# Vector-engine half-drop search in the FFN phase: keys taken from the SiLU output, up-product moved later, first pair peeled

A Trainium2 kernel in raw Bass, reviewed for correctness before it was run.

## The reference

~~~python
import numpy as np
import jax
import jax.numpy as jnp
def _softmax(x, axis=-1):
    return jax.nn.softmax(x, axis=axis)
def _gelu(x):
    return jax.nn.gelu(x, approximate=True)
def _silu(x):
    return jax.nn.silu(x)
def _sigmoid(x):
    return jax.nn.sigmoid(x)
def _layernorm(x, axis=-1, eps=1e-05):
    m = jnp.mean(x, axis=axis, keepdims=True)
    v = jnp.var(x, axis=axis, keepdims=True)
    return (x - m) / jnp.sqrt(v + eps)
def _scatter_add(tgt, idx, src, axis=0):
    return tgt.at[idx].add(src)
def _segment_sum(src, seg, n):
    return jax.ops.segment_sum(src, seg, n)
kernel_name = 'mk_adaln_attn_ffn_d1_seqx_r8_79da38'
def setup_inputs(seed: int=0):
    np.random.seed(seed)
    _w = jnp.asarray
    def _rec_inputs():
        import jax
        import jax.numpy as jnp
        _rk = jax.random.key(seed)
        x = -0.0005207 + 1.001 * jax.random.normal(jax.random.fold_in(_rk, 1), (8, 128, 512), jnp.float32)
        _lenS = 128 - jax.random.randint(jax.random.fold_in(_rk, 7), (8,), 0, max(1, 128 // 4) + 1, jnp.int32)
        _lenS2 = 128 - jax.random.randint(jax.random.fold_in(_rk, 8), (8,), 0, max(1, 128 // 4) + 1, jnp.int32)
        itok_Bx16_0_63 = jax.random.randint(jax.random.fold_in(_rk, 11), (8, 16), 0, 64, jnp.int32)
        itok_B_207_1644 = jax.random.randint(jax.random.fold_in(_rk, 12), (8,), 207, 1645, jnp.int32)
        itok_B_1_14 = jax.random.randint(jax.random.fold_in(_rk, 13), (8,), 1, 15, jnp.int32)
        return (x, itok_Bx16_0_63, itok_B_207_1644, itok_B_1_14)
    x, itok_Bx16_0_63, itok_B_207_1644, itok_B_1_14 = _rec_inputs()
    def _L0_cond_setup():
        import jax, jax.numpy as jnp
        import numpy as np
        B, S, HID = (4, 128, 512)
        D, HQ, HK = (128, 32, 8)
        PAGES, PSIZE, NPP = (64, 32, 16)
        THETA = 10000.0
        EPS = 1e-06
        SCALE = 1.0 / float(np.sqrt(D))
        def _rmsnorm(t, w):
            var = jnp.mean(t * t, axis=-1, keepdims=True)
            return t * jax.lax.rsqrt(var + EPS) * w
        def _rope(t, pos):
            inv_freq = 1.0 / THETA ** (jnp.arange(0, D, 2, dtype=jnp.float32) / D)
            freqs = pos[..., None].astype(jnp.float32) * inv_freq
            cos = jnp.cos(freqs)[:, :, None, :]
            sin = jnp.sin(freqs)[:, :, None, :]
            t1, t2 = (t[..., :D // 2], t[..., D // 2:])
            return jnp.concatenate([t1 * cos - t2 * sin, t2 * cos + t1 * sin], axis=-1)
        key = jax.random.key(seed)
        ks = jax.random.split(key, 10)
        x = jax.random.normal(ks[0], (B, S, HID), jnp.float32)
        Wq = jax.random.normal(ks[1], (HQ * D, HID), jnp.float32) * 0.02
        Wk = jax.random.normal(ks[2], (HK * D, HID), jnp.float32) * 0.02
        Wv = jax.random.normal(ks[3], (HK * D, HID), jnp.float32) * 0.02
        Wo = jax.random.normal(ks[4], (HID, HQ * D), jnp.float32) * 0.02
        q_norm_w = jax.random.uniform(ks[5], (D,), jnp.float32)
        k_norm_w = jax.random.uniform(ks[6], (D,), jnp.float32)
        k_cache = jax.random.normal(ks[7], (PAGES, PSIZE, HK, D), jnp.float32)
        v_cache = jax.random.normal(ks[8], (PAGES, PSIZE, HK, D), jnp.float32)
        block_table = jnp.arange(B * NPP, dtype=jnp.int32).reshape(B, NPP)
        cache_seqlens = jax.random.randint(ks[9], (B,), 0, 475).astype(jnp.int32)
        return dict(x=x, Wq=Wq, Wk=Wk, Wv=Wv, Wo=Wo, q_norm_w=q_norm_w, k_norm_w=k_norm_w, k_cache=k_cache, v_cache=v_cache, block_table=block_table, cache_seqlens=cache_seqlens)
    _L0_cond_all = _L0_cond_setup()
    _L0_cond_in = {k: v for k, v in _L0_cond_all.items() if k in ('Wq', 'Wk', 'Wv', 'Wo', 'q_norm_w', 'k_norm_w', 'k_cache', 'v_cache')}
    del _L0_cond_all
    def _L0_attn_setup():
        import jax, jax.numpy as jnp
        import numpy as np
        K_FACTOR = 0.5
        key = jax.random.key(seed)
        k1, k2, k3, k4 = jax.random.split(key, 4)
        B, S, H, I = (1, 256, 512, 1376)
        x = jax.random.normal(k1, (B, S, H), dtype=jnp.float32)
        w_gate = jax.random.normal(k2, (I, H), dtype=jnp.float32) * 0.02
        w_up = jax.random.normal(k3, (I, H), dtype=jnp.float32) * 0.02
        w_down = jax.random.normal(k4, (H, I), dtype=jnp.float32) * 0.02
        return {'x': x, 'w_gate': w_gate, 'w_up': w_up, 'w_down': w_down}
    _L0_attn_all = _L0_attn_setup()
    _L0_attn_in = {k: v for k, v in _L0_attn_all.items() if k in ('w_gate', 'w_up', 'w_down')}
    del _L0_attn_all
    def _L0_cond2_setup():
        import jax, jax.numpy as jnp
        import numpy as np
        B, S, D_IN = (8, 256, 512)
        A, D_OUT = (16, 512)
        key = jax.random.key(seed)
        k1, k2, k3 = jax.random.split(key, 3)
        x = jax.random.normal(k1, (B, S, D_IN), dtype=jnp.float32)
        weight = jax.random.normal(k2, (A, D_OUT, D_IN), dtype=jnp.float32) * 0.02
        adapter_ids = jax.random.randint(k3, (B,), 0, A, dtype=jnp.int64)
        return {'x': x, 'weight': weight, 'adapter_ids': adapter_ids}
    _L0_cond2_all = _L0_cond2_setup()
    _L0_cond2_in = {k: v for k, v in _L0_cond2_all.items() if k in ('weight',)}
    del _L0_cond2_all
    def _L0_ffn_setup():
        import jax, jax.numpy as jnp
        import numpy as np
        OUT_FEATURES = 512
        IN_FEATURES = 512
        def _unpack_int4_symmetric(packed, n_values):
            high = packed >> 4 & 15
            low = packed & 15
            interleaved = jnp.stack([high, low], axis=-1).reshape(-1)[:n_values]
            return interleaved.astype(jnp.float32) - 8.0
        key = jax.random.key(seed)
        k1, k2, k3, k4, k5 = jax.random.split(key, 5)
        x = jax.random.normal(k1, (4, 256, IN_FEATURES), dtype=jnp.float32)
        packed_w = jax.random.randint(k2, (OUT_FEATURES * IN_FEATURES // 2,), 0, 32, dtype=jnp.int32)
        packed_b = jax.random.randint(k3, (OUT_FEATURES // 2,), 0, 32, dtype=jnp.int32)
        scale_w = jax.random.uniform(k4, (), dtype=jnp.float32) * 0.01 + 0.0001
        scale_b = jax.random.uniform(k5, (), dtype=jnp.float32) * 0.01 + 0.0001
        return {'x': x, 'packed_w': packed_w, 'packed_b': packed_b, 'scale_w': scale_w, 'scale_b': scale_b}
    _L0_ffn_all = _L0_ffn_setup()
    _L0_ffn_in = {k: v for k, v in _L0_ffn_all.items() if k in ('packed_w', 'packed_b', 'scale_w', 'scale_b')}
    del _L0_ffn_all
    return {'x': x, 'itok_Bx16_0_63': itok_Bx16_0_63, 'itok_B_207_1644': itok_B_207_1644, 'itok_B_1_14': itok_B_1_14, 'L0_cond_Wq': _L0_cond_in['Wq'], 'L0_cond_Wk': _L0_cond_in['Wk'], 'L0_cond_Wv': _L0_cond_in['Wv'], 'L0_cond_Wo': _L0_cond_in['Wo'], 'L0_cond_q_norm_w': _L0_cond_in['q_norm_w'], 'L0_cond_k_norm_w': _L0_cond_in['k_norm_w'], 'L0_cond_k_cache': _L0_cond_in['k_cache'], 'L0_cond_v_cache': _L0_cond_in['v_cache'], 'L0_attn_w_gate': _L0_attn_in['w_gate'], 'L0_attn_w_up': _L0_attn_in['w_up'], 'L0_attn_w_down': _L0_attn_in['w_down'], 'L0_cond2_weight': _L0_cond2_in['weight'], 'L0_ffn_packed_w': _L0_ffn_in['packed_w'], 'L0_ffn_packed_b': _L0_ffn_in['packed_b'], 'L0_ffn_scale_w': _L0_ffn_in['scale_w'], 'L0_ffn_scale_b': _L0_ffn_in['scale_b']}
def reference(x, itok_Bx16_0_63, itok_B_207_1644, itok_B_1_14, L0_cond_Wq, L0_cond_Wk, L0_cond_Wv, L0_cond_Wo, L0_cond_q_norm_w, L0_cond_k_norm_w, L0_cond_k_cache, L0_cond_v_cache, L0_attn_w_gate, L0_attn_w_up, L0_attn_w_down, L0_cond2_weight, L0_ffn_packed_w, L0_ffn_packed_b, L0_ffn_scale_w, L0_ffn_scale_b):
    import jax
    import jax.numpy as jnp
    def _L0_cond_ref(x, Wq, Wk, Wv, Wo, q_norm_w, k_norm_w, k_cache, v_cache, block_table, cache_seqlens):
        import jax, jax.numpy as jnp
        import numpy as np
        B, S, HID = (4, 128, 512)
        D, HQ, HK = (128, 32, 8)
        PAGES, PSIZE, NPP = (64, 32, 16)
        THETA = 10000.0
        EPS = 1e-06
        SCALE = 1.0 / float(np.sqrt(D))
        def _rmsnorm(t, w):
            var = jnp.mean(t * t, axis=-1, keepdims=True)
            return t * jax.lax.rsqrt(var + EPS) * w
        def _rope(t, pos):
            inv_freq = 1.0 / THETA ** (jnp.arange(0, D, 2, dtype=jnp.float32) / D)
            freqs = pos[..., None].astype(jnp.float32) * inv_freq
            cos = jnp.cos(freqs)[:, :, None, :]
            sin = jnp.sin(freqs)[:, :, None, :]
            t1, t2 = (t[..., :D // 2], t[..., D // 2:])
            return jnp.concatenate([t1 * cos - t2 * sin, t2 * cos + t1 * sin], axis=-1)
        bsz, seqlen, _ = x.shape
        q = jnp.einsum('bsd,ed->bse', x, Wq).reshape(bsz, seqlen, HQ, D)
        k = jnp.einsum('bsd,ed->bse', x, Wk).reshape(bsz, seqlen, HK, D)
        v = jnp.einsum('bsd,ed->bse', x, Wv).reshape(bsz, seqlen, HK, D)
        q = _rmsnorm(q, q_norm_w)
        k = _rmsnorm(k, k_norm_w)
        pos = cache_seqlens[:, None] + jnp.arange(seqlen)[None, :]
        q = _rope(q, pos)
        k = _rope(k, pos)
        L = NPP * PSIZE
        kc = k_cache[block_table].reshape(bsz, L, HK, D)
        vc = v_cache[block_table].reshape(bsz, L, HK, D)
        k_all = jnp.concatenate([kc, k], axis=1)
        v_all = jnp.concatenate([vc, v], axis=1)
        valid_c = jnp.arange(L)[None, :] < cache_seqlens[:, None]
        valid = jnp.concatenate([valid_c, jnp.ones((bsz, seqlen), dtype=bool)], axis=1)
        rep = HQ // HK
        k_all = jnp.repeat(k_all, rep, axis=2)
        v_all = jnp.repeat(v_all, rep, axis=2)
        scores = jnp.einsum('bqhd,bkhd->bhqk', q, k_all) * SCALE
        scores = jnp.where(valid[:, None, None, :], scores, -1e+30)
        probs = jax.nn.softmax(scores, axis=-1)
        o = jnp.einsum('bhqk,bkhd->bqhd', probs, v_all)
        o = o.reshape(bsz, seqlen, HQ * D)
        return jnp.einsum('bse,de->bsd', o, Wo)
    def _L0_attn_ref(x, w_gate, w_up, w_down):
        import jax, jax.numpy as jnp
        import numpy as np
        K_FACTOR = 0.5
        s = jax.nn.silu(jnp.einsum('bsh,ih->bsi', x, w_gate))
        B, S, I = s.shape
        k = int(K_FACTOR * I)
        _, idx = jax.lax.top_k(-jnp.abs(s), k)
        flat = s.reshape(B * S, I)
        rows = jnp.arange(B * S)[:, None]
        flat = flat.at[rows, idx.reshape(B * S, k)].set(0.0)
        s = flat.reshape(B, S, I)
        s = s * jnp.einsum('bsh,ih->bsi', x, w_up)
        return jnp.einsum('bsi,hi->bsh', s, w_down)
    def _L0_cond2_ref(x, weight, adapter_ids):
        import jax, jax.numpy as jnp
        import numpy as np
        B, S, D_IN = (8, 256, 512)
        A, D_OUT = (16, 512)
        w = weight[adapter_ids]
        return jnp.einsum('bij,bkj->bik', x, w)
    def _L0_ffn_ref(x, packed_w, packed_b, scale_w, scale_b):
        import jax, jax.numpy as jnp
        import numpy as np
        OUT_FEATURES = 512
        IN_FEATURES = 512
        def _unpack_int4_symmetric(packed, n_values):
            high = packed >> 4 & 15
            low = packed & 15
            interleaved = jnp.stack([high, low], axis=-1).reshape(-1)[:n_values]
            return interleaved.astype(jnp.float32) - 8.0
        qw = _unpack_int4_symmetric(packed_w, OUT_FEATURES * IN_FEATURES)
        W = (scale_w * qw).reshape(OUT_FEATURES, IN_FEATURES)
        qb = _unpack_int4_symmetric(packed_b, OUT_FEATURES)
        b = scale_b * qb
        return jnp.einsum('bsi,oi->bso', x, W) + b
    x = x + _L0_attn_ref(_L0_cond_ref(x, L0_cond_Wq, L0_cond_Wk, L0_cond_Wv, L0_cond_Wo, L0_cond_q_norm_w, L0_cond_k_norm_w, L0_cond_k_cache, L0_cond_v_cache, itok_Bx16_0_63, itok_B_207_1644), L0_attn_w_gate, L0_attn_w_up, L0_attn_w_down)
    x = x + _L0_ffn_ref(_L0_cond2_ref(x, L0_cond2_weight, itok_B_1_14), L0_ffn_packed_w, L0_ffn_packed_b, L0_ffn_scale_w, L0_ffn_scale_b)
    return x
_drawn_inputs = setup_inputs
def setup_inputs(seed=0):
    import zlib
    import numpy as np
    out = dict(_drawn_inputs(seed))
    spreads = {}
    factors = {}
    for name, (base, spread) in spreads.items():
        noise = np.random.default_rng([zlib.crc32(name.encode()), seed]).standard_normal(out[name].shape)
        drawn = base * np.exp(spread * noise) if base else spread * noise
        out[name] = jnp.asarray(drawn.astype(out[name].dtype))
    for name, factor in factors.items():
        out[name] = (out[name] * factor).astype(out[name].dtype)
    return out
~~~

## The kernel before

This version passed the check below.

Parts that the change does not touch are left out, as marked.

~~~python
from contextlib import ExitStack
import concourse.bass as bass
from concourse import mybir
F32 = mybir.dt.float32
F32R = mybir.dt.float32r
BF16 = mybir.dt.bfloat16
I32 = mybir.dt.int32
U32 = mybir.dt.uint32
U16 = mybir.dt.uint16
ALU = mybir.AluOpType
ACT = mybir.ActivationFunctionType
P = 128
B, S, DM = 8, 128, 512
D, HQ, HK = 128, 32, 8
REP = HQ // HK
PAGES, PSIZE, NPP = 64, 32, 16
L = NPP * PSIZE
KEYS = L + S
HALF = KEYS // 2
NK = DM // P
NC = L // P
NJ = KEYS // P
GQ = REP * D
GW = GQ + 2 * D
STEPS = HK * B
EPS = 1e-6
SOFTMAX_SCALE = float(D) ** -0.5
NEG = -1e30
FI = 1376
DROP = FI // 2
FCH = [(i * P, min(P, FI - i * P)) for i in range((FI + P - 1) // P)]
BANKS3 = [(0, 512), (512, 512), (1024, FI - 1024)]
ROUND = 1.5 * 2.0 ** 23
TWO_PI = (6.28125, 0.0019350051879882812, 3.0199157663446503e-07)
PI = 3.141592653589793
Q_CALLS = 3
W_PIECES = [(slice(0, 2), slice(0, GQ)), (slice(2, NK), slice(0, GQ)), (slice(0, NK), slice(GQ, GW))]
WO_HALVES = [slice(0, REP // 2), slice(REP // 2, REP)]
ALL_BANKS = range(len(BANKS3))
LAST_BANK = len(BANKS3) - 1
UNPACKED = 7
TOP = 16
SORT_LINKS, DESCENT_LINKS = 7, 2 + (1 + 3 * 16) + 1
PLAIN_LINKS, TIE_LINKS = 0, 4
LINKS = (1 + 1 + 3 * 15) + 4 + DESCENT_LINKS + 1 + TIE_LINKS
FLAGS = 3 + 5
WU_ON_DVE = 3
UP_AT = 8
FIRST = 3
SINES_READY = 10
TABLES_READY = SINES_READY + 1
MASK_READY = TABLES_READY + 1
PI_IN = 3.1415925
C_ID, C_INV, C_PART, C_LANE, C_RANK = 0, 128, 192, 193, 194
C_KEY = C_RANK + TOP
C_ALL = C_KEY + L
WG_AT = {STEPS - 3: (0, 1), STEPS - 2: (2,), STEPS - 1: (3,)}
def live(s):
    return not isinstance(s, int) or 0 <= s < STEPS
def wait(eng, sem, n):
    if not isinstance(n, int) or n > 0:
        eng.wait_ge(sem, n)
def at_most(n):
    return min(n, STEPS) if isinstance(n, int) else n
def aligned(at):
    return -(-at // 32) * 32
def product3(pe, out, left, right, start, stop):
    pe.matmul(out, left[0], right[0], start=start, stop=False)
    pe.matmul(out, left[0], right[1], start=False, stop=False)
    return pe.matmul(out, left[1], right[0], start=False, stop=stop)
def adaln_attn_ffn(nc, xt, xn, lens, pages, ids, wqkv, wo, qw, kw, kc, vc, wg, wu, wd, wa, pw, pb, scales,
                   consts, out):
    with ExitStack() as whole:
        def semaphore(name):
            return whole.enter_context(nc.semaphore(name))
        def tensors(stack):
            return lambda name, shape, dt=F32: stack.enter_context(nc.sbuf_tensor(name, shape, dt))
# ... lines 78 to 81 left out
        const_in = semaphore("const_in")
        table_in = semaphore("table_in")
        x0_in = semaphore("x0_in")
        xt_in = semaphore("xt_in")
        w0_in = [semaphore(f"w0_in{n}") for n in range(3)]
        w_in = semaphore("w_in")
        wo_in = semaphore("wo_in")
        k_in = [semaphore(f"k_in{n}") for n in range(2)]
        v_in = [semaphore(f"v_in{n}") for n in range(2)]
        xt_hi_done = semaphore("xt_hi_done")
        x0_lo_done = semaphore("x0_lo_done")
        xt_lo_done = semaphore("xt_lo_done")
        w_hi_done = [semaphore(f"w_hi_done{n}") for n in range(3)]
        w_lo_done = [semaphore(f"w_lo_done{n}") for n in range(3)]
        wo_hi_done = semaphore("wo_hi_done")
        wo_lo_done = [semaphore(f"wo_lo_done{n}") for n in range(2)]
        setup_dve = semaphore("setup_dve")
        setup_pool = semaphore("setup_pool")
        sines_done = semaphore("sines_done")
        held = semaphore("held")
        idx_ready = semaphore("idx_ready")
        q_chunks = semaphore("q_chunks")
        kv_projected = semaphore("kv_projected")
        q_copied = semaphore("q_copied")
        kv_copied = semaphore("kv_copied")
        squares_done = semaphore("squares_done")
        eps_added = semaphore("eps_added")
        rstd_done = semaphore("rstd_done")
        ropeq_parts = semaphore("ropeq_parts")
        ropek_parts = semaphore("ropek_parts")
        ropeq_done = semaphore("ropeq_done")
        ropek_done = semaphore("ropek_done")
        kc_turned = semaphore("kc_turned")
        q_turned = semaphore("q_turned")
        kn_turned = semaphore("kn_turned")
        kc_hi_done = semaphore("kc_hi_done")
        q_hi_done = semaphore("q_hi_done")
        kn_hi_done = semaphore("kn_hi_done")
        kc_lo_done = semaphore("kc_lo_done")
        q_lo_done = semaphore("q_lo_done")
        kn_lo_done = semaphore("kn_lo_done")
        scored = [semaphore(f"scored{h}") for h in range(REP)]
        max_done = [semaphore(f"max_done{h}") for h in range(REP)]
        shift_done = [semaphore(f"shift_done{h}") for h in range(REP)]
        exp_done = [semaphore(f"exp_done{h}") for h in range(REP)]
        recip_done = semaphore("recip_done")
        probs_done = semaphore("probs_done")
        p_turned = [semaphore(f"p_turned{j}") for j in range(NJ)]
        p_hi_done = [semaphore(f"p_hi_done{j}") for j in range(NJ)]
        p_lo_done = [semaphore(f"p_lo_done{j}") for j in range(NJ)]
        v_hi_done = semaphore("v_hi_done")
        v_lo_done = semaphore("v_lo_done")
        valued = semaphore("valued")
        o_hi_done = semaphore("o_hi_done")
        o_lo_done = semaphore("o_lo_done")
        o_projected = semaphore("o_projected")
        acc_added = semaphore("acc_added")
        wg_in = semaphore("wg_in")
        wg_hi_done = semaphore("wg_hi_done")
        wg_lo_done = semaphore("wg_lo_done")
# ... lines 142 to 145 left out
        with ExitStack() as phase1:
            sb = tensors(phase1)
            ps = lambda name, n: phase1.enter_context(nc.psum_tensor(name, [P, n], F32))
# ... lines 149 to 206 left out
            with nc.Block() as block:
# ... lines 208 to 234 left out
                def _(pool):
# ... lines 236 to 252 left out
                    def gather_k(s, b, g):
                        if b == 0 and not (isinstance(g, int) and g == 0):
                            hold([(place, s // 2 * (NC * 16)) for place in k_in + v_in])
                            pool.tensor_scalar(idx[:, :], idx[:, :], 1.0, None, ALU.add).then_inc(idx_ready, 1)
                        hold([(idx_ready, g + 1), (kc_turned, s - 1)])
                        for c in range(NC):
# ... lines 259 to 303 left out
                def _(pe):
# ... lines 305 to 343 left out
                    def scores(s, heads):
# ... lines 345 to 347 left out
                        for h in heads:
                            wait(pe, max_done[(h + 2) % REP], s if h < 2 else s + 1)
                            for a in range(2):
                                last = product3(pe, score_ps[h % 2][:, 512 * a:512 * a + HALF],
# ... lines 352 to 434 left out
                def _(act):
                    def split_w(g, n):
# ... lines 437 to 441 left out
                        if n < 2:
                            wait(act, q_chunks, g * (B * Q_CALLS) - (0 if n else Q_CALLS - 1))
                        else:
                            wait(act, kv_projected, g * B)
# ... lines 446 to 770 left out
        small_in = semaphore("small_in")
        wu_in = semaphore("wu_in")
        wd_in = semaphore("wd_in")
        wa_in = semaphore("wa_in")
        xn_in = semaphore("xn_in")
        out_done = semaphore("out_done")
        wu_hi_done = semaphore("wu_hi_done")
        wu_lo_done = semaphore("wu_lo_done")
        unpacked = semaphore("unpacked")
        c_copied = semaphore("c_copied")
        c_turned = semaphore("c_turned")
        ct_copied = semaphore("ct_copied")
        ct_hi_done = semaphore("ct_hi_done")
        ct_lo_done = semaphore("ct_lo_done")
        gated = semaphore("gated")
        upped = semaphore("upped")
        silu_done = semaphore("silu_done")
        abs_done = semaphore("abs_done")
        search = [semaphore(f"search{j}") for j in range(2)]
        flags = semaphore("flags")
        held_dve = semaphore("held_dve")
        edges_done = semaphore("edges_done")
        sides_done = semaphore("sides_done")
        su_done = semaphore("su_done")
        h_done = semaphore("h_done")
        h_turned = [semaphore(f"h_turned{n}") for n in range(3)]
        h_copied = [semaphore(f"h_copied{n}") for n in range(3)]
        downed = semaphore("downed")
        down_copied = semaphore("down_copied")
        x1_done = semaphore("x1_done")
        x1_turned = semaphore("x1_turned")
        x1_copied = semaphore("x1_copied")
        adapted = semaphore("adapted")
        y_copied = semaphore("y_copied")
        y_turned = semaphore("y_turned")
        yt_copied = semaphore("yt_copied")
        yt_hi_done = semaphore("yt_hi_done")
        yt_lo_done = semaphore("yt_lo_done")
        int4_done = semaphore("int4_done")
        int4_scaled = semaphore("int4_scaled")
        x1b_done = semaphore("x1b_done")
        res_done = semaphore("res_done")
        with ExitStack() as phase2:
            sb = tensors(phase2)
            ps = lambda name, n: phase2.enter_context(nc.psum_tensor(name, [P, n], F32))
            gu_ps = [ps(f"gu_ps{j}", 1536) for j in range(2)]
            turn2_ps, out_ps = ps("turn2_ps", 512), ps("out_ps", 512)
            NF = len(FCH)
            sb("placed_by_hand", [P, 3, NK, FI])
            wu_lo = sb("wu_lo", [P, NK, FI], F32R)
            wu_raw = nc.alloc_sbuf_tensor_at("wu_raw", [P, NK, FI], F32, offset=aligned(nc.sbuf_base))
            wd_sb = sb("wd_sb", [P, NF, DM])
            wf = sb("wf", [P, 2, 2, DM], F32R)
# ... lines 824 to 826 left out
            wa_sb = sb("wa_sb", [P, NK, DM])
            pair = lambda name, shape, dt=F32: [sb(f"{name}{j}", shape, dt) for j in range(2)]
            s_sb = pair("s_sb", [P, FI])
            m_sb = pair("m_sb", [P, FI])
            key_junk = pair("key_junk", [P, 2, FI], U16)
            key, junk = ([t[:, n, :] for t in key_junk] for n in range(2))
            sorting = [t[:, :, :].rearrange("p n k -> p (n k)").bitcast(F32) for t in key_junk]
            key2 = [t[:, :] for t in pair("key2", [P, FI], U16)]
            ct_hi, ct_lo = (pair(n, [P, DM], F32R) for n in ("ct_hi", "ct_lo"))
            tried, count, taken, reach, high, low, room = (pair(n, [P, 1]) for n in
                                                    ("tried", "count", "taken", "reach", "high", "low", "room"))
            edge = pair("edge", [P, 2], U16)
            top = pair("top", [P, TOP])
            chosen = pair("chosen", [P, TOP])
            many, many_turned = sb("many", [P, 32]), sb("many_turned", [P, 32])
            any_many = sb("any_many", [P, 1], I32)
            c_sb = sb("c_sb", [P, DM])
            ht = sb("ht", [P, NF, S])
            xn_sb = sb("xn_sb", [P, DM])
            x1 = sb("x1", [P, DM])
            y = sb("y", [P, DM])
            yt_hi, yt_lo = sb("yt_hi", [P, DM], F32R), sb("yt_lo", [P, DM], F32R)
            HT_JOBS = [FCH[0:4], FCH[4:8], FCH[8:]]
            pw_sb = ht[:, 0:2 * NK, :].rearrange("p (a k) t -> p a (k t)", a=2).bitcast(I32)
            nibble = m_sb[1][:, 0:2 * DM].rearrange("p (a n) -> p a n", a=2).bitcast(I32)
            bias_i = x1[:, :].rearrange("p (n t) -> p n t", t=2).bitcast(I32)
            pb_sb = y[:, 0:DM // 2].bitcast(I32)
            first_ps = [turn2_ps, out_ps]
            first_ct = [c_sb[:, :], s_sb[1][:, 0:DM]]
            warm = sb("warm", [P, 1])
            def split_up(eng, k):
                eng.wait_ge(wu_hi_done, k + 1)
                eng.tensor_tensor(wu_lo[:, k, :], wu_raw[:, k, :], wu_hi[:, k, :].bitcast(F32), ALU.subtract)\
                    .then_inc(wu_lo_done, 1)
            with nc.Block() as block:
                @block.sync
                def _(sp):
                    sp.dma_start(pw_sb[:, :, :], pw).then_inc(small_in, 16)
# ... lines 865 to 869 left out
                    for b in range(B):
# ... lines 871 to 876 left out
                        if b == 0:
                            last = FCH[-1][1]
                            sp.wait_ge(wu_lo_done, NK)
                            sp.dma_start(wd_sb[:, 0:NF - 1, :],
                                         wd[0:(NF - 1) * P, :].rearrange("(c p) n -> p c n", p=P)).then_inc(wd_in, 16)
                            sp.dma_start(wd_sb[0:last, NF - 1, :], wd[(NF - 1) * P:FI, :]).then_inc(wd_in, 16)
                        else:
                            sp.dma_start(out[(b - 1) * S:b * S, :], acc[:, b - 1, :]).then_inc(out_done, 16)
                    sp.wait_ge(res_done, B)
# ... lines 886 to 888 left out
                def _(pe):
# ... lines 890 to 894 left out
                    def products(j, w, bank):
                        at, n = BANKS3[bank]
                        for k in range(NK):
                            turn = slice(k * P, (k + 1) * P)
                            last = product3(pe, gu_ps[j][:, at:at + n], (ct_hi[j][:, turn], ct_lo[j][:, turn]),
                                            (w[0][:, k, at:at + n], w[1][:, k, at:at + n]), k == 0, k == NK - 1)
                        return last
                    def gate(i, j, banks):
                        for bank in banks:
                            if bank == 0:
                                wait(pe, ct_lo_done, i + 1)
                                wait(pe, su_done, i - 1)
                            last = products(j, (wg_hi, wg_lo), bank)
                        if bank == LAST_BANK:
                            last.then_inc(gated, 1)
                    def up(i, j, banks):
                        for bank in banks:
                            if bank == 0:
                                wait(pe, silu_done, i + 1)
                            last = products(j, (wu_hi, wu_lo), bank)
                        if bank == LAST_BANK:
                            last.then_inc(upped, 1)
                    def turn_h(i, j, n):
                        if n == 0:
                            wait(pe, h_done, i + 1)
                            wait(pe, yt_copied, i)
                        else:
                            wait(pe, h_copied[n - 1], i + 1)
                        for m, (at, width) in enumerate(HT_JOBS[n]):
                            last = pe.transpose(turn2_ps[0:width, m * P:(m + 1) * P], m_sb[j][:, at:at + width], ident)
                        last.then_inc(h_turned[n], 1)
                    def down(i):
                        wait(pe, h_copied[2], i + 1)
                        for c, (at, width) in enumerate(FCH):
                            last = pe.matmul(out_ps[:, :], ht[0:width, c, :], wd_sb[0:width, c, :],
                                             start=(c == 0), stop=(c == NF - 1))
                        last.then_inc(downed, 1)
# ... lines 932 to 1015 left out
                def _(act):
# ... lines 1017 to 1026 left out
                    def silu(i, j):
                        wait(act, gated, i + 1)
                        wait(act, h_done, i - 1)
                        act.activation(s_sb[j][:, :], gu_ps[j][:, 0:FI], ACT.Silu).then_inc(silu_done, 1)
                    def magnitudes(i, j):
                        wait(act, silu_done, i + 1)
                        act.activation(m_sb[j][:, :], s_sb[j][:, :], ACT.Abs).then_inc(abs_done, 1)
                    def sides(i, j):
                        wait(act, abs_done, i + 1)
# ... lines 1036 to 1109 left out
                    for j in range(2):
                        sides(j, j)
                    with act.Fori(0, B // 2 - 2) as p:
                        body(act.snap(p * 2), True, True)
                    body(B - 4, True, False)
                    body(B - 2, False, False)
                @block.gpsimd
                def _(pool):
# ... lines 1118 to 1121 left out
                    def tail(i):
# ... lines 1123 to 1131 left out
                        wait(pool, x1b_done, i + 1)
                        to = acc[:, i, :] if isinstance(i, int) else \
                            acc[:, bass.ds(i, 1), :].rearrange("p o n -> p (o n)")
                        pool.tensor_tensor(to, y[:, :], xn_sb[:, :], ALU.add).then_inc(res_done, 1)
# ... lines 1136 to 1148 left out
                    for j in range(2):
                        front(2 + j, j)
                    with pool.Fori(0, B // 2 - 2) as p:
                        body(pool.snap(p * 2), True)
                    body(B - 4, False)
                    body(B - 2, False)
                @block.vector
                def _(dve):
                    links = [0]
                    def link(instruction):
                        links[0] += 1
                        instruction.then_inc(unpacked, 1)
                        dve.wait_ge(unpacked, links[0])
                    def drop_lower_halves(i0, pair_no):
                        n = [0, 0]
                        def then(j, instruction):
                            n[j] += 1
                            instruction.then_inc(search[j], 1)
                        def after(j):
                            dve.wait_ge(search[j], pair_no * LINKS + (1 + n[j]))
                        def hold(j):
                            after(j)
                            dve.sem_inc(held_dve, 1)
                        def count_below(j, keys, threshold):
                            after(j)
                            then(j, dve.tensor_scalar(junk[j], keys[j], threshold[j][:, :], None, ALU.is_lt,
                                                      ALU.add, accum_out=count[j][:, :]))
                        def judge(j, below, bit):
                            after(j)
                            then(j, dve.tensor_scalar(taken[j][:, :], count[j][:, :], below[j], 2.0 ** bit,
                                                      ALU.is_lt, ALU.mult))
                        def try_next(j, bit, result):
                            after(j)
                            then(j, dve.scalar_tensor_tensor((tried if bit else result)[j][:, :], taken[j][:, :],
                                                             -(2.0 ** (bit - 1)) if bit else -1.0, tried[j][:, :],
                                                             ALU.add, ALU.add))
                        def descend(bits, keys, below, result, between={}):
                            for j in range(2):
                                after(j)
                                then(j, dve.memset(tried[j][:, :], 2.0 ** (bits - 1)))
                            for bit in range(bits - 1, -1, -1):
                                count_below(0, keys, tried)
                                if bit < bits - 1:
                                    try_next(1, bit + 1, result)
                                judge(0, below, bit)
                                if bit in between:
                                    between[bit]()
                                count_below(1, keys, tried)
                                try_next(0, bit, result)
                                judge(1, below, bit)
                            try_next(1, 0, result)
                        def times_up():
                            for j in range(2):
                                dve.wait_ge(upped, i0 + (j + 1))
                                dve.tensor_tensor(s_sb[j][:, :], gu_ps[j][:, 0:FI], s_sb[j][:, :], ALU.mult)\
                                    .then_inc(su_done, 1)
                        halves = [m[:, :].bitcast(U16).rearrange("p (n t) -> p n t", t=2) for m in m_sb]
                        for j in range(2):
                            dve.wait_ge(abs_done, i0 + (j + 1))
                            after(j)
                            then(j, dve.tensor_copy(key[j], halves[j][:, :, 1]))
                        descend(15, key, [DROP - 0.5] * 2, high, {UP_AT: times_up})
                        shares = [t.bitcast(BF16) for t in key2]
                        for j in range(2):
                            count_below(j, key, high)
                        for j in range(2):
                            after(j)
                            then(j, dve.tensor_scalar(shares[j], key[j], high[j][:, :], -1.0, ALU.is_equal, ALU.mult))
                        for j in range(2):
                            after(j)
                            then(j, dve.tensor_scalar(room[j][:, :], count[j][:, :], -1.0, DROP - 0.5,
                                                      ALU.mult, ALU.add))
                        def sort_keys(j):
                            after(j)
                            then(j, dve.scalar_tensor_tensor(sorting[j], halves[j][:, :, 0], -65536.0, shares[j],
                                                             ALU.add, ALU.mult))
                        def set_edges():
                            for j in range(2):
                                after(j)
                                dve.tensor_copy(edge[j][:, 0:1], low[j][:, :])
                                dve.tensor_copy(edge[j][:, 1:2], high[j][:, :]).then_inc(edges_done, 1)
                        f = [0]
                        def flag(instruction):
                            f[0] += 1
                            instruction.then_inc(flags, 1)
                        def after_flag():
                            dve.wait_ge(flags, pair_no * FLAGS + (1 + f[0]))
                        def turn_flag():
                            after_flag()
# ... lines 1238 to 1240 left out
                            flag(dve.tensor_reduce(any_many[:, :], many_turned[:, :], mybir.AxisListType.X, ALU.max))
                        def flagged():
                            after_flag()
                            dve.sem_inc(held_dve, 1)
                            blocks = [dve.value_load(any_many[q:q + 1, 0:1], min_val=0, max_val=1)
                                      for q in range(0, P, 32)]
                            return blocks[0] + blocks[1] + blocks[2] + blocks[3]
                        after(0)
                        after(1)
                        after_flag()
                        flag(dve.tensor_scalar(many[:, 0:1], room[0][:, :], room[1][:, :], TOP - 1.0,
                                               ALU.max, ALU.is_gt))
                        turn_flag()
                        gather_flag()
                        for j in range(2):
                            sort_keys(j)
                        start, f_start = list(n), f[0]
                        with dve.If(flagged() < 1):
                            for j in range(2):
                                hold(j)
                                then(j, dve.max(top[j][:, 0:8], sorting[j]))
                            for j in range(2):
                                hold(j)
                                then(j, dve.match_replace(sorting[j], top[j][:, 0:8], sorting[j], -1.0))
                            for j in range(2):
                                hold(j)
                                then(j, dve.max(top[j][:, 8:TOP], sorting[j]))
                            for j in range(2):
                                after(j)
                                then(j, dve.scalar_tensor_tensor(chosen[j][:, :], cst[:, C_RANK:C_KEY], room[j][:, :],
                                                                 top[j][:, :], ALU.is_equal, ALU.mult,
                                                                 accum_out=taken[j][:, :]))
                            for j in range(2):
                                after(j)
                                then(j, dve.tensor_scalar(low[j][:, :], taken[j][:, :], -1.0, 65536.0,
                                                          ALU.mult, ALU.add))
                            set_edges()
                            for result, compare in ((reach, ALU.is_ge), (count, ALU.is_gt)):
                                for j in range(2):
                                    after(j)
                                    then(j, dve.tensor_scalar(chosen[j][:, :], top[j][:, :], taken[j][:, :], None,
                                                              compare, ALU.add, accum_out=result[j][:, :]))
                            after(0)
                            flag(dve.tensor_tensor(tried[0][:, :], reach[0][:, :], room[0][:, :], ALU.subtract))
                            after(1)
                            after_flag()
                            flag(dve.scalar_tensor_tensor(tried[1][:, :], reach[1][:, :], room[1][:, :],
                                                          tried[0][:, :], ALU.subtract, ALU.max))
                            after_flag()
                            flag(dve.tensor_scalar(many[:, 0:1], tried[1][:, :], 1.0, None, ALU.is_gt))
                            for j in range(2):
                                assert n[j] == start[j] + SORT_LINKS
                                dve.sem_inc(search[j], DESCENT_LINKS - SORT_LINKS)
                        n[:], f[0] = start, f_start
                        with dve.Else():
                            for j in range(2):
                                after(j)
                                then(j, dve.tensor_scalar(sorting[j], sorting[j], 1.0, -1.0, ALU.max, ALU.mult))
                            for j in range(2):
                                after(j)
                                then(j, dve.tensor_scalar(key2[j], sorting[j], 65536.0, None, ALU.add))
                            descend(16, key2, [r[:, :] for r in room], low)
                            for j in range(2):
                                count_below(j, key2, low)
                            assert n == [m + DESCENT_LINKS for m in start]
                            set_edges()
                            flag(dve.memset(many[:, 0:1], 1.0))
                            f[0] += 2
                            dve.sem_inc(flags, 2)
                        for j in range(2):
                            after(j)
                            then(j, dve.scalar_tensor_tensor(room[j][:, :], count[j][:, :], -1.0, room[j][:, :],
                                                             ALU.mult, ALU.add))
                        turn_flag()
                        gather_flag()
                        assert f[0] == FLAGS
                        start = list(n)
                        with dve.If(flagged() < 1):
                            for j in range(2):
                                dve.wait_ge(sides_done, i0 + (j + 1))
                                dve.wait_ge(su_done, i0 + (j + 1))
                                dve.scalar_tensor_tensor(m_sb[j][:, :], key[j].bitcast(BF16), 0.0, s_sb[j][:, :],
                                                         ALU.is_lt, ALU.mult).then_inc(h_done, 1)
                                dve.sem_inc(search[j], TIE_LINKS - PLAIN_LINKS)
                        with dve.Else():
                            for j in range(2):
                                side, equal, rank, kept = (key[j].bitcast(BF16), junk[j].bitcast(BF16), key2[j],
                                                           junk[j].bitcast(BF16))
                                after(j)
                                then(j, dve.tensor_scalar(room[j][:, :], room[j][:, :], 1.0, None, ALU.add))
                                dve.wait_ge(sides_done, i0 + (j + 1))
                                after(j)
                                then(j, dve.tensor_scalar(equal, side, 0.0, None, ALU.is_equal))
                                after(j)
                                then(j, dve.tensor_tensor_scan(rank, equal, equal, 0.0, ALU.add, ALU.bypass))
                                after(j)
                                then(j, dve.scalar_tensor_tensor(kept, rank, room[j][:, :], side,
                                                                 ALU.is_gt, ALU.subtract))
                                after(j)
                                dve.wait_ge(su_done, i0 + (j + 1))
                                dve.scalar_tensor_tensor(m_sb[j][:, :], kept, 0.0, s_sb[j][:, :], ALU.is_gt, ALU.mult)\
                                    .then_inc(h_done, 1)
                                assert n[j] == LINKS
                    dve.wait_ge(small_in, 4 * 16)
                    for parity in range(2):
                        shift4 = 0 if parity else 4
                        link(dve.tensor_scalar(nibble[:, :, :], pw_sb[:, :, :], shift4, 15, ALU.arith_shift_right,
                                               ALU.bitwise_and))
                        link(dve.tensor_scalar(wf[:, :, parity, :], nibble[:, :, :], -8.0, None, ALU.add))
                        link(dve.tensor_scalar(bias_i[:, :, parity], pb_sb[:, :], shift4, 15, ALU.arith_shift_right,
                                               ALU.bitwise_and))
                    link(dve.tensor_scalar(bias[:, :], bias_i[:, :, :].rearrange("p n t -> p (n t)"), -8.0,
                                           scl[:, 1:2], ALU.add, ALU.mult))
                    assert links[0] == UNPACKED
                    for j in range(2):
                        dve.memset(taken[j][:, :], 0.0).then_inc(search[j], 1)
                    dve.memset(many[:, :], 0.0).then_inc(flags, 1)
                    for k in range(WU_ON_DVE):
                        split_up(dve, k)
                    with dve.Fori(0, B // 2) as p:
                        drop_lower_halves(dve.snap(p * 2), p)
_INS = ["xt", "xn", "lens", "pages", "ids", "wqkv", "wo", "qw", "kw", "kc", "vc", "wg", "wu", "wd", "wa", "pw", "pb",
        "scales", "consts"]
def kernel(x, itok_Bx16_0_63, itok_B_207_1644, itok_B_1_14, L0_cond_Wq, L0_cond_Wk, L0_cond_Wv, L0_cond_Wo,
           L0_cond_q_norm_w, L0_cond_k_norm_w, L0_cond_k_cache, L0_cond_v_cache, L0_attn_w_gate, L0_attn_w_up,
           L0_attn_w_down, L0_cond2_weight, L0_ffn_packed_w, L0_ffn_packed_b, L0_ffn_scale_w, L0_ffn_scale_b):
    import numpy as np
    import concourse.bacc as bacc
    from concourse.bass_utils import run_bass_kernel_spmd
    x, pages, lens, ids = (np.asarray(a) for a in (x, itok_Bx16_0_63, itok_B_207_1644, itok_B_1_14))
    wq, wk, wv, wo = (np.asarray(a) for a in (L0_cond_Wq, L0_cond_Wk, L0_cond_Wv, L0_cond_Wo))
    by_head = [w.reshape(HK, -1, NK, P).transpose(0, 3, 2, 1) for w in (wq, wk, wv)]
    chunked = lambda w: np.asarray(w).T.reshape(NK, P, -1).transpose(1, 0, 2)
    consts = np.zeros((P, C_ALL), np.float32)
    consts[:, C_ID:C_ID + P] = np.eye(P)
# ... lines 1376 to 1400 left out
    )
    nc = bacc.Bacc("TRN2", target_bir_lowering=False, num_devices=1)
    arrays = {n: np.ascontiguousarray(arrays[n]) for n in _INS}
    args = [nc.dram_tensor(n, a.shape, mybir.dt.from_np(a.dtype), kind="ExternalInput").ap() for n, a in arrays.items()]
    out = nc.dram_tensor("out", (B * S, DM), F32, kind="ExternalOutput").ap()
# ... lines 1406 to 1409 left out
~~~

## The change

The search for the smaller half of the gate activations now starts from the SiLU result itself: the upper 16 bits of `s_sb`, masked with `0x7FFF`, become the key, so the search no longer waits for the Abs pass. Multiplication by the up projection moves out of the descent into the gaps around the two flag gathers, and `sort_keys` fills other gaps. The first pair is peeled and keeps the multiplication inside its descent. For that pair the low halves are saved in the still idle `ht` before `s_sb` is overwritten.

~~~diff
--- before.py
+++ after.py
@@ -44,9 +44,9 @@
 PLAIN_LINKS, TIE_LINKS = 0, 4
 LINKS = (1 + 1 + 3 * 15) + 4 + DESCENT_LINKS + 1 + TIE_LINKS
 FLAGS = 3 + 5
 WU_ON_DVE = 3
-UP_AT = 8
+EARLY = 8
 FIRST = 3
 SINES_READY = 10
 TABLES_READY = SINES_READY + 1
 MASK_READY = TABLES_READY + 1
@@ -848,8 +848,10 @@
             yt_hi, yt_lo = sb("yt_hi", [P, DM], F32R), sb("yt_lo", [P, DM], F32R)
             HT_JOBS = [FCH[0:4], FCH[4:8], FCH[8:]]
             pw_sb = ht[:, 0:2 * NK, :].rearrange("p (a k) t -> p a (k t)", a=2).bitcast(I32)
             nibble = m_sb[1][:, 0:2 * DM].rearrange("p (a n) -> p a n", a=2).bitcast(I32)
+            first_lows = [ht[:, :, :].rearrange("p c t -> p (c t)").bitcast(U16)[:, j * FI:(j + 1) * FI]
+                          for j in range(2)]
             bias_i = x1[:, :].rearrange("p (n t) -> p n t", t=2).bitcast(I32)
             pb_sb = y[:, 0:DM // 2].bitcast(I32)
             first_ps = [turn2_ps, out_ps]
             first_ct = [c_sb[:, :], s_sb[1][:, 0:DM]]
@@ -1158,9 +1160,9 @@
                     def link(instruction):
                         links[0] += 1
                         instruction.then_inc(unpacked, 1)
                         dve.wait_ge(unpacked, links[0])
-                    def drop_lower_halves(i0, pair_no):
+                    def drop_lower_halves(i0, pair_no, early=False):
                         n = [0, 0]
                         def then(j, instruction):
                             n[j] += 1
                             instruction.then_inc(search[j], 1)
@@ -1196,19 +1198,26 @@
                                 count_below(1, keys, tried)
                                 try_next(0, bit, result)
                                 judge(1, below, bit)
                             try_next(1, 0, result)
-                        def times_up():
-                            for j in range(2):
-                                dve.wait_ge(upped, i0 + (j + 1))
-                                dve.tensor_tensor(s_sb[j][:, :], gu_ps[j][:, 0:FI], s_sb[j][:, :], ALU.mult)\
-                                    .then_inc(su_done, 1)
-                        halves = [m[:, :].bitcast(U16).rearrange("p (n t) -> p n t", t=2) for m in m_sb]
+                        halves = [s[:, :].bitcast(U16).rearrange("p (n t) -> p n t", t=2) for s in s_sb]
                         for j in range(2):
+                            dve.wait_ge(silu_done, i0 + (j + 1))
+                            after(j)
+                            if early:
+                                dve.tensor_copy(first_lows[j], halves[j][:, :, 0])
+                            if early:
+                                dve.tensor_copy(first_lows[j], halves[j][:, :, 0])
+                            then(j, dve.tensor_scalar(key[j], halves[j][:, :, 1], 0x7FFF, None, ALU.bitwise_and))
+                        lows = first_lows if early else [h[:, :, 0] for h in halves]
+                        def times_up(j):
+                            after(j)
                             dve.wait_ge(abs_done, i0 + (j + 1))
-                            after(j)
-                            then(j, dve.tensor_copy(key[j], halves[j][:, :, 1]))
-                        descend(15, key, [DROP - 0.5] * 2, high, {UP_AT: times_up})
+                            dve.wait_ge(upped, i0 + (j + 1))
+                            dve.tensor_tensor(s_sb[j][:, :], gu_ps[j][:, 0:FI], s_sb[j][:, :], ALU.mult)\
+                                .then_inc(su_done, 1)
+                        descend(15, key, [DROP - 0.5] * 2, high, {EARLY: lambda: [times_up(j) for j in range(2)]}
+                                if early else {})
                         shares = [t.bitcast(BF16) for t in key2]
                         for j in range(2):
                             count_below(j, key, high)
                         for j in range(2):
@@ -1219,9 +1228,9 @@
                             then(j, dve.tensor_scalar(room[j][:, :], count[j][:, :], -1.0, DROP - 0.5,
                                                       ALU.mult, ALU.add))
                         def sort_keys(j):
                             after(j)
-                            then(j, dve.scalar_tensor_tensor(sorting[j], halves[j][:, :, 0], -65536.0, shares[j],
+                            then(j, dve.scalar_tensor_tensor(sorting[j], lows[j], -65536.0, shares[j],
                                                              ALU.add, ALU.mult))
                         def set_edges():
                             for j in range(2):
                                 after(j)
@@ -1249,12 +1258,14 @@
                         after(1)
                         after_flag()
                         flag(dve.tensor_scalar(many[:, 0:1], room[0][:, :], room[1][:, :], TOP - 1.0,
                                                ALU.max, ALU.is_gt))
+                        sort_keys(0)
                         turn_flag()
+                        sort_keys(1)
                         gather_flag()
-                        for j in range(2):
-                            sort_keys(j)
+                        if not early:
+                            times_up(0)
                         start, f_start = list(n), f[0]
                         with dve.If(flagged() < 1):
                             for j in range(2):
                                 hold(j)
@@ -1312,8 +1323,10 @@
                             then(j, dve.scalar_tensor_tensor(room[j][:, :], count[j][:, :], -1.0, room[j][:, :],
                                                              ALU.mult, ALU.add))
                         turn_flag()
                         gather_flag()
+                        if not early:
+                            times_up(1)
                         assert f[0] == FLAGS
                         start = list(n)
                         with dve.If(flagged() < 1):
                             for j in range(2):
@@ -1356,10 +1369,11 @@
                         dve.memset(taken[j][:, :], 0.0).then_inc(search[j], 1)
                     dve.memset(many[:, :], 0.0).then_inc(flags, 1)
                     for k in range(WU_ON_DVE):
                         split_up(dve, k)
-                    with dve.Fori(0, B // 2) as p:
-                        drop_lower_halves(dve.snap(p * 2), p)
+                    drop_lower_halves(0, 0, early=True)
+                    with dve.Fori(0, B // 2 - 1) as p:
+                        drop_lower_halves(dve.snap(p * 2 + 2), dve.snap(p + 1))
 _INS = ["xt", "xn", "lens", "pages", "ids", "wqkv", "wo", "qw", "kw", "kc", "vc", "wg", "wu", "wd", "wa", "pw", "pb",
         "scales", "consts"]
 def kernel(x, itok_Bx16_0_63, itok_B_207_1644, itok_B_1_14, L0_cond_Wq, L0_cond_Wk, L0_cond_Wv, L0_cond_Wo,
            L0_cond_q_norm_w, L0_cond_k_norm_w, L0_cond_k_cache, L0_cond_v_cache, L0_attn_w_gate, L0_attn_w_up,
~~~

## The check

The check is the build for the chip, then a run in the instruction-level simulator with its race detector on. The run must end, and the outputs must be finite and agree with the reference within bounds. The ways it can end:

A. it passes
B. a data race: two accesses to the same memory (SBUF, PSUM or DRAM) that nothing orders, a PSUM bank conflict among them
C. a semaphore race: a wait that different increments can meet, or an increment or clear that is not ordered with a wait and can change what the wait sees
D. deadlock or hang: instructions wait on each other for ever, whether the build finds the cycle, the simulator stops, or the run times out
E. NaN or inf turns up in an output or on the way
F. wrong values: finite, but they differ from the reference by more than the check allows
G. a read of memory that was never written or still holds another tile's data, or an access out of bounds
H. the build refuses the kernel: no space, an operand or instruction that the hardware rules do not allow, or a check of the builder such as low-precision accumulation
I. the chip stops the program with an error

## The review, before the run

**Key values.** `halves` now views `s_sb`. Bitwise AND of the upper half with `0x7FFF` gives the upper half of |s|, and the lower half is the same for s and |s|. Input and output are both U16, so the bit operation needs no conversion. `sides` on the Scalar engine still compares against `m_sb`, which holds the same magnitudes. Safe.

**s_sb.** ACT writes it in `silu`, which waits on `h_done` i-1, so the previous item on the same j is finished. DVE reads it after `silu_done`. `times_up` overwrites it only after `after(j)`, `abs_done` (ACT's Abs has read it) and `upped`. In the loop, `sort_keys(j)` reads `lows[j]` before `times_up(j)`, and `after(j)` covers that read. In the peeled pair the overwrite comes at bit 8, but the lows come from `first_lows`. Safe.

**key[j].** It is now written after `silu_done` instead of `abs_done`. Since `silu` waits for `h_done` of item i-2, the last reads of the old `key[j]` are still covered.

**ht as first_lows.** `ht` holds 11*128 = 1408 words, or 2816 U16; two slices of 1376 need 2752, so it fits. The front holds `pw_sb`, whose last reads are waited for in `link`. The visible consumer chain reaches `ht` only after `h_done`, `turn_h` and the copy, and DVE has waited for both `sort_keys` by then. Safe as far as the shown lines go.

**Counts.** Each j still makes one key link, one `sort_keys` link and the same descent, so `LINKS` = 47+4+52+1+4 = 108 and the asserts hold. `times_up` adds no `search` increment. `FLAGS` stays 8. `su_done` still rises twice per pair, j = 0 then j = 1. The peeled call uses pair 0; the loop runs three trips with `p + 1` and `p * 2 + 2`, covering pairs 1 to 3 and items 2 to 7.

**Deadlock.** `times_up(0)` needs only `abs_done` and `upped` of its own item. Between it and `times_up(1)` DVE waits only on its own `search` and `flags`. The waits on `sides_done` come later. PE's `gate`, waiting for `su_done` i-1, is delayed but gains no cycle. `gu_ps[j]` is not rewritten before that increment, so there is no new PSUM conflict.

**Least trusted place.** In the opening loop the block `if early: dve.tensor_copy(first_lows[j], halves[j][:, :, 0])` stands twice. For each j, two Vector instructions write the same 1376 U16 elements of `ht`. The first carries no `then_inc`, and nothing waits between them. The `after(j)` above them covers only earlier work, and the next increment belongs to the key instruction after both.

The data would be identical, so values cannot suffer. The later read in `sort_keys` is covered by the key link, in the same way as the first, unincremented copy in `set_edges`. That precedent covers only disjoint bytes, `0:1` and `1:2`, followed by a wait on a later increment. It does not order two writes of the same bytes.

The Trainium skill's page "VectorE: DVE Perf Modes" says the drain between Vector instructions does not make a same-engine read-after-write safe and that a semaphore removes the stale read. It measured read-after-write, not write-after-write. Elsewhere the search waits before it reuses a buffer, even on its own engine: `after_flag()` stands before the first write of `many` after its memset, and `after(j)` stands before `times_up` overwrites what DVE has just read. A detector that needs a semaphore between conflicting accesses on one pipelined engine stops at the second copy, early in pair 0. One that treats same-engine writes as ordered lets it pass, and nothing else visible fails.

Chances: A 0.37, B 0.52, C 0.02, D 0.02, E 0.01, F 0.02, G 0.02, H 0.02, I 0.00.

Forecast: B

## The result

The version failed with a data race.

~~~text
RaceCondition: Single-core race (core 0)
WRITE(ht) without proper synchronization with prior op WRITE(ht) which is DVE instruction #2329, but this WRITE is only synchronized with DVE instructions through #2323.
Prior Instruction I-6367 : DVE TensorCopy wait:S[search0]>=1 out=[dt.uint16@ht_set:[[2816, 128], [1, 1376]]] in=[dt.uint16@s_sb0_set:[[2752, 128], [2, 1376]]] 
Current Instruction I-6368 : DVE TensorCopy out=[dt.uint16@ht_set:[[2816, 128], [1, 1376]]] in=[dt.uint16@s_sb0_set:[[2752, 128], [2, 1376]]] 
~~~

## The repair

A later version passed the same check. Against the failing version:

~~~diff
--- before.py
+++ after.py
@@ -1199,20 +1199,18 @@
                                 try_next(0, bit, result)
                                 judge(1, below, bit)
                             try_next(1, 0, result)
                         halves = [s[:, :].bitcast(U16).rearrange("p (n t) -> p n t", t=2) for s in s_sb]
                         for j in range(2):
                             dve.wait_ge(silu_done, i0 + (j + 1))
                             after(j)
                             if early:
                                 dve.tensor_copy(first_lows[j], halves[j][:, :, 0])
-                            if early:
-                                dve.tensor_copy(first_lows[j], halves[j][:, :, 0])
                             then(j, dve.tensor_scalar(key[j], halves[j][:, :, 1], 0x7FFF, None, ALU.bitwise_and))
                         lows = first_lows if early else [h[:, :, 0] for h in halves]
                         def times_up(j):
                             after(j)
                             dve.wait_ge(abs_done, i0 + (j + 1))
                             dve.wait_ge(upped, i0 + (j + 1))
                             dve.tensor_tensor(s_sb[j][:, :], gu_ps[j][:, 0:FI], s_sb[j][:, :], ALU.mult)\
                                 .then_inc(su_done, 1)
                         descend(15, key, [DROP - 0.5] * 2, high, {EARLY: lambda: [times_up(j) for j in range(2)]}
~~~

## Why

The fault is a Vector instruction that stands twice. In the opening loop of `drop_lower_halves` the pair of lines `if early:` and `dve.tensor_copy(first_lows[j], halves[j][:, :, 0])` is written two times in a row. With `early=True` both are emitted for each `j`, and both write the same slice of `ht`.

The message names the first such pair. Both instructions are DVE TensorCopy, both read `s_sb0` with a step of 2 and a count of 1376, and both write `ht` with the pattern `[[2816, 128], [1, 1376]]`. That is `j = 0` of the peeled call `drop_lower_halves(0, 0, early=True)`, which lies outside any loop of the chip.

The first copy waits for `S[search0]>=1`. That is `after(0)` with nothing yet counted: `pair_no * LINKS + (1 + n[j])` = 0 * 108 + 1 + 0 = 1. The increment that meets it comes from `dve.memset(taken[j][:, :], 0.0).then_inc(search[j], 1)` for `j = 0`.

Between that memset and the copy the code issues the memset of `taken[1]`, the memset of `many` and three `split_up` subtractions (`WU_ON_DVE = 3`). Counting only these data instructions, the copy comes six after the memset, and 2329 - 6 = 2323. This fits the message's "only synchronized with DVE instructions through #2323". That the tool numbers instructions this way is inferred from the fit.

The first copy carries no `then_inc`, and the second carries no wait. So when the second copy writes, DVE's last observed completion is still #2323, while the earlier writer of the same bytes is #2329. The detector does not accept program order on the Vector engine as ordering two writes of the same bytes, so it reports write against write.

The increment that would cover the first copy is the one on the key instruction, `then(j, dve.tensor_scalar(key[j], halves[j][:, :, 1], 0x7FFF, None, ALU.bitwise_and))`, and this comes after both copies. It orders the copy against the later read in `sort_keys`, but not against the second copy.

The repair deletes one of the two copies. That is its only change, so it decides the matter. It is a cure and not a silencing: the second writer is gone, and nothing needed it, since it repeated the same transfer from an unchanged source. The remaining copy still has no increment of its own, and the repaired version passes. The detector therefore accepted the key instruction's increment as covering the copy for the read in `sort_keys`.

The pass also clears the rest of the change as far as this check goes: keys taken from `s_sb`, the reuse of `ht`, the moved `times_up` and `sort_keys`, and the peeled pair.

The `j = 1` copies repeat the pattern on the second slice. The tool stopped at `j = 0`, so a report for `j = 1` was not run. Keeping both copies with an increment on the first and a wait before the second should also order them; this was not run and would serve no purpose.

## On a chip

By the code, the two copies move identical bytes from a source that does not change between them, so whichever lands last leaves the same data; the likely cost is only the time of one extra copy for each `j`. The Trainium skill's page "VectorE: DVE Perf Modes" reports stale data for a same-engine read after a write without a semaphore, but gives no measurement for two writes, so nothing shown settles that case on silicon.

## The review in hindsight

The review was right, in letter and in place. The deciding step was noticing that the block "stands twice" and then asking what completes the first copy: "The first carries no `then_inc`, and nothing waits between them."

It also kept this case apart from the un-incremented copy in `set_edges`, by noting that there the two writes fall on disjoint bytes. The repaired version supports that distinction: one copy without an increment passes, two on the same bytes do not.

Its remaining doubt was whether the detector orders writes of one engine by program order. The clue it cited, `after_flag()` before `many` is written again after its memset, pointed the right way. Its argument that values could not suffer agrees with the code, and it did not let that argument decide the letter.

## What to carry to other kernels

When an edit moves or adds lines on the Vector engine, look for two instructions that write the same bytes, and check that between them stands an explicit drain or a wait for an increment on the first or on a later Vector data instruction, directly or through another engine that has waited for it; program order on the Vector engine did not satisfy the race detector here. That the two writes carry equal data did not excuse them. Here the detector accepted a copy without its own increment for a later reader, because the increment on the next Vector data instruction was waited on in between. For such a write, check which increment covers it, and that the wait on that increment stands before each later instruction that touches the same bytes.
